# Reworked PSUM hand-offs in the 255-step Householder tridiagonalisation loop: row broadcasts, squared norm and history copy across PE, ACT, DVE

A Trainium2 kernel in raw Bass, reviewed for correctness before it was run.

## The reference

~~~python
import numpy as np
import jax
import jax.numpy as jnp
def _softmax(x, axis=-1):
    return jax.nn.softmax(x, axis=axis)
def _gelu(x):
    return jax.nn.gelu(x, approximate=True)
def _silu(x):
    return jax.nn.silu(x)
def _sigmoid(x):
    return jax.nn.sigmoid(x)
def _layernorm(x, axis=-1, eps=1e-05):
    m = jnp.mean(x, axis=axis, keepdims=True)
    v = jnp.var(x, axis=axis, keepdims=True)
    return (x - m) / jnp.sqrt(v + eps)
def _scatter_add(tgt, idx, src, axis=0):
    return tgt.at[idx].add(src)
def _segment_sum(src, seg, n):
    return jax.ops.segment_sum(src, seg, n)
kernel_name = 'mk_adj_preln_d2_adj_r2_e2e5a5'
def setup_inputs(seed: int=0):
    np.random.seed(seed)
    _w = jnp.asarray
    def _rec_inputs():
        import jax
        import jax.numpy as jnp
        _gk = jax.random.key(seed)
        x = -0.0003929 + 0.9999 * jax.random.normal(jax.random.fold_in(_gk, 1), (32, 256, 128), jnp.float32)
        _a = jax.random.bernoulli(jax.random.fold_in(_gk, 2), 0.015625, (256, 256))
        _a = jnp.logical_or(_a, jnp.swapaxes(_a, -1, -2))
        _a = jnp.logical_or(_a, jnp.eye(256, dtype=bool))
        _af = _a.astype(jnp.float32)
        _d = jnp.maximum(_af.sum(-1), 1.0) ** (-0.5)
        _af = _af * _d[..., :, None] * _d[..., None, :]
        adj = _af
        return (x, adj)
    x, adj = _rec_inputs()
    def _L0_gnn_setup():
        import jax, jax.numpy as jnp
        import numpy as np
        B, N, D_IN, HID, D_OUT = (64, 512, 128, 128, 128)
        key = jax.random.key(seed)
        kf, ka, kw1, kw2 = jax.random.split(key, 4)
        features = jax.random.normal(kf, (B, N, D_IN), dtype=jnp.float32)
        A = jax.random.uniform(ka, (N, N), dtype=jnp.float32)
        A = 0.5 * (A + A.T)
        lim1 = float(np.sqrt(6.0 / (D_IN + HID)))
        lim2 = float(np.sqrt(6.0 / (HID + D_OUT)))
        W1 = jax.random.uniform(kw1, (D_IN, HID), minval=-lim1, maxval=lim1, dtype=jnp.float32)
        b1 = jnp.zeros((HID,), jnp.float32)
        W2 = jax.random.uniform(kw2, (HID, D_OUT), minval=-lim2, maxval=lim2, dtype=jnp.float32)
        b2 = jnp.zeros((D_OUT,), jnp.float32)
        return {'features': features, 'A': A, 'W1': W1, 'b1': b1, 'W2': W2, 'b2': b2}
    _L0_gnn_all = _L0_gnn_setup()
    _L0_gnn_in = {k: v for k, v in _L0_gnn_all.items() if k in ('W1', 'b1', 'W2', 'b2')}
    del _L0_gnn_all
    def _L1_gnn_setup():
        import jax, jax.numpy as jnp
        import numpy as np
        B, T, D, H = (64, 1024, 128, 128)
        MAX_SKIP = 4
        def _lstm_last(Wih, Whh, bih, bhh, xs):
            N, _, Hd = xs.shape
            bias = bih + bhh
            def step(carry, x_t):
                h, c = carry
                g = x_t @ Wih.T + h @ Whh.T + bias
                i, f, gg, o = jnp.split(g, 4, axis=-1)
                c = jax.nn.sigmoid(f) * c + jax.nn.sigmoid(i) * jnp.tanh(gg)
                h = jax.nn.sigmoid(o) * jnp.tanh(c)
                return ((h, c), None)
            init = (jnp.zeros((N, Hd), xs.dtype), jnp.zeros((N, Hd), xs.dtype))
            (h_last, _), _ = jax.lax.scan(step, init, jnp.swapaxes(xs, 0, 1))
            return h_last
        key = jax.random.key(seed)
        ks = jax.random.split(key, 8)
        s = 0.05
        x = jax.random.normal(ks[0], (B, T, D), jnp.float32)
        adj = jax.random.uniform(ks[1], (T, T), jnp.float32) / T
        Wg0 = jax.random.normal(ks[2], (D, H), jnp.float32) * s
        bg0 = jnp.zeros((H,), jnp.float32)
        Wg1 = jax.random.normal(ks[3], (H, H), jnp.float32) * s
        bg1 = jnp.zeros((H,), jnp.float32)
        Wih = jax.random.normal(ks[4], (MAX_SKIP, 4 * H, H), jnp.float32) * s
        Whh = jax.random.normal(ks[5], (MAX_SKIP, 4 * H, H), jnp.float32) * s
        bih = jax.random.normal(ks[6], (MAX_SKIP, 4 * H), jnp.float32) * s
        bhh = jax.random.normal(ks[7], (MAX_SKIP, 4 * H), jnp.float32) * s
        return dict(x=x, adj=adj, Wg0=Wg0, bg0=bg0, Wg1=Wg1, bg1=bg1, Wih=Wih, Whh=Whh, bih=bih, bhh=bhh)
    _L1_gnn_all = _L1_gnn_setup()
    _L1_gnn_in = {k: v for k, v in _L1_gnn_all.items() if k in ('Wg0', 'bg0', 'Wg1', 'bg1', 'Wih', 'Whh', 'bih', 'bhh')}
    del _L1_gnn_all
    return {'x': x, 'adj': adj, 'L0_gnn_W1': _L0_gnn_in['W1'], 'L0_gnn_b1': _L0_gnn_in['b1'], 'L0_gnn_W2': _L0_gnn_in['W2'], 'L0_gnn_b2': _L0_gnn_in['b2'], 'L1_gnn_Wg0': _L1_gnn_in['Wg0'], 'L1_gnn_bg0': _L1_gnn_in['bg0'], 'L1_gnn_Wg1': _L1_gnn_in['Wg1'], 'L1_gnn_bg1': _L1_gnn_in['bg1'], 'L1_gnn_Wih': _L1_gnn_in['Wih'], 'L1_gnn_Whh': _L1_gnn_in['Whh'], 'L1_gnn_bih': _L1_gnn_in['bih'], 'L1_gnn_bhh': _L1_gnn_in['bhh']}
def reference(x, adj, L0_gnn_W1, L0_gnn_b1, L0_gnn_W2, L0_gnn_b2, L1_gnn_Wg0, L1_gnn_bg0, L1_gnn_Wg1, L1_gnn_bg1, L1_gnn_Wih, L1_gnn_Whh, L1_gnn_bih, L1_gnn_bhh):
    import jax
    import jax.numpy as jnp
    def _L0_gnn_ref(features, A, W1, b1, W2, b2):
        import jax, jax.numpy as jnp
        import numpy as np
        B, N, D_IN, HID, D_OUT = (64, 512, 128, 128, 128)
        deg = jnp.sum(A, axis=0) + jnp.sum(A, axis=1) - jnp.diagonal(A)
        d_inv_sqrt = jnp.where(deg > 0, jax.lax.rsqrt(deg), 0.0)
        L = jnp.diag(deg) - A
        L_norm = d_inv_sqrt[:, None] * L * d_inv_sqrt[None, :]
        _, U = jnp.linalg.eigh(L_norm)
        agg = jnp.einsum('mn,bnd->bmd', U.T, features)
        h = jax.nn.relu(agg @ W1 + b1)
        out = h @ W2 + b2
        return jnp.einsum('nm,bmd->bnd', U, out)
    def _L1_gnn_ref(x, adj, Wg0, bg0, Wg1, bg1, Wih, Whh, bih, bhh):
        import jax, jax.numpy as jnp
        import numpy as np
        B, T, D, H = (64, 1024, 128, 128)
        MAX_SKIP = 4
        def _lstm_last(Wih, Whh, bih, bhh, xs):
            N, _, Hd = xs.shape
            bias = bih + bhh
            def step(carry, x_t):
                h, c = carry
                g = x_t @ Wih.T + h @ Whh.T + bias
                i, f, gg, o = jnp.split(g, 4, axis=-1)
                c = jax.nn.sigmoid(f) * c + jax.nn.sigmoid(i) * jnp.tanh(gg)
                h = jax.nn.sigmoid(o) * jnp.tanh(c)
                return ((h, c), None)
            init = (jnp.zeros((N, Hd), xs.dtype), jnp.zeros((N, Hd), xs.dtype))
            (h_last, _), _ = jax.lax.scan(step, init, jnp.swapaxes(xs, 0, 1))
            return h_last
        h = jax.nn.relu(jnp.einsum('ts,bsh->bth', adj, x @ Wg0 + bg0))
        h = jax.nn.relu(jnp.einsum('ts,bsh->bth', adj, h @ Wg1 + bg1))
        Bv, Tv, Hd = h.shape
        for p in range(1, MAX_SKIP + 1):
            nw = Tv // p
            wins = h[:, :nw * p, :].reshape(Bv * nw, p, Hd)
            last = _lstm_last(Wih[p - 1], Whh[p - 1], bih[p - 1], bhh[p - 1], wins)
            idx = jnp.arange(nw) * p + (p - 1)
            h = h.at[:, idx, :].set(last.reshape(Bv, nw, Hd))
        return h
    h = jnp.maximum(_layernorm(x, axis=-1), 0.0)
    x = x + _L0_gnn_ref(h, adj, L0_gnn_W1, L0_gnn_b1, L0_gnn_W2, L0_gnn_b2)
    h = jnp.maximum(_layernorm(x, axis=-1), 0.0)
    x = x + _L1_gnn_ref(h, adj, L1_gnn_Wg0, L1_gnn_bg0, L1_gnn_Wg1, L1_gnn_bg1, L1_gnn_Wih, L1_gnn_Whh, L1_gnn_bih, L1_gnn_bhh)
    return x
_drawn_inputs = setup_inputs
def setup_inputs(seed=0):
    import zlib
    import numpy as np
    out = dict(_drawn_inputs(seed))
    spreads = {'L0_gnn_b1': (0.0, 0.1),
     'L0_gnn_b2': (0.0, 0.1),
     'L1_gnn_bg0': (0.0, 0.8),
     'L1_gnn_bg1': (0.0, 0.8)}
    factors = {'L1_gnn_Wg0': 8.0,
     'L1_gnn_Wg1': 8.0,
     'L1_gnn_Wih': 7.944,
     'L1_gnn_Whh': 8.0,
     'L1_gnn_bih': 3.172,
     'L1_gnn_bhh': 3.219}
    for name, (base, spread) in spreads.items():
        noise = np.random.default_rng([zlib.crc32(name.encode()), seed]).standard_normal(out[name].shape)
        drawn = base * np.exp(spread * noise) if base else spread * noise
        out[name] = jnp.asarray(drawn.astype(out[name].dtype))
    for name, factor in factors.items():
        out[name] = (out[name] * factor).astype(out[name].dtype)
    return out
~~~

## The kernel before

This version failed with a data race:

~~~text
PsumBankConflict: PSUM bank conflict (core 0): DVE READ(bank4) and the earlier PE WRITE(bank4) both use PSUM bank 4, partitions 0-31, and nothing orders them: the earlier instruction is PE instruction #17 and engine DVE is only synchronized with PE instructions through #16. Two engines may not access one 2048-byte PSUM bank within the same 32-partition quadrant at the same time, reads included and whether or not their bytes overlap (here partitions 0-127 on PE and 0-127 on DVE): the bank is one single-ported RAM per partition and the hardware does not arbitrate. On trn2 the NEFF runs to completion and NRT reports TRAINIUM_NC_ERROR_TYPE_PSUM_COLLISION (NRT_EXEC_COMPLETED_WITH_ERR, code 1004), a colliding read can return corrupted data and a colliding Activation or DVE write is mostly dropped; measured for every pairing of a PE write, an Activation read or write and a DVE read or write in one block, clean across quadrants and across banks. Order the two with a semaphore wait, or put them on different banks. (neuron-cc's scheduler fences such pairs, in a pass concourse does not run; Tile serializes the accesses to each PSUM bank.)
Prior Instruction I-6599 :  PE Matmult out=[dt.float32@bank4_set+128:[[512, 128], [1, 128]]] in=[dt.float32@ident_set:[[512, 128], [1, 128]], dt.float32@O_set+5120:[[8192, 128], [0, 128]]] start_tensor_calc=True stop_tensor_calc=True is_transpose=True tile_size=(128, 128) tile_position=(0, 0)  update:S[xrow_ready]++1
[cut]
~~~

Parts that the change does not touch are left out, as marked.

~~~python
from contextlib import ExitStack
import concourse.bass as bass
from concourse import mybir
F32 = mybir.dt.float32
BF16 = mybir.dt.bfloat16
ALU = mybir.AluOpType
ACT = mybir.ActivationFunctionType
AX = mybir.AxisListType
P = 128
TINY = 1e-30
E2_MIN = 1e-20
SEED = 1e-15
BIG = 1e15
MINOR_MIN = 1e-25
EPS = 1e-5
N_SKIP = 4
GATE = {"i": 0, "f": 1, "g": 2, "o": 3}
def gnn_kernel(nc, x, adj, W1, b1, W2, b2, Wg0, bg0, Wg1, bg1, Wih, Whh, bih, bhh, out):
    BATCH, N, D = x.shape
    NB = N // P
    K = N - 1
    WIDE_STEPS = P - 1
    CH = 16
    STEPS = N // 2
    ROWS = P // 2
    LANES = N // ROWS
    NCH = STEPS // CH
    WIDTH = (64, 128, 64)
    PTS = max(WIDTH)
    FINE = PTS // LANES
    SPAN = 4.0
    SWEEPS = len(WIDTH)
    CUTS = N // 16 - 1
    PAIRS = BATCH // 2
    GROUPS = BATCH // 4
    SLOTS = 4
    PHASE = {p: [(p, t, None) for t in range(p)] for p in range(2, N_SKIP + 1)}
    PHASE[1] = [(1, 0, 0), (1, 0, 1)]
    SETS = PAIRS // SLOTS
    UNITS = []
# ... lines 41 to 45 left out
    NU = len(UNITS)
    W3 = N // 3
    SIX = ((W3 + 1) // 2, W3 // 2)
    assert D == P and NB == 2
    with ExitStack() as ctx:
        def sb(name, shape, dt=F32):
            return ctx.enter_context(nc.sbuf_tensor(name, shape, dt))
        def sem(name):
            return ctx.enter_context(nc.semaphore(name))
        bank = [ctx.enter_context(nc.psum_tensor(f"bank{i}", [P, 512], F32)) for i in range(8)]
# ... lines 56 to 61 left out
        X = sb("X", [P, NB, BATCH, D])
        H = sb("H", [P, NB, BATCH, D])
        O = sb("O", [P, NB, BATCH, D])
        W1s = sb("W1s", [P, D]); W2s = sb("W2s", [P, D]); Wg0s = sb("Wg0s", [P, D]); Wg1s = sb("Wg1s", [P, D])
        bias_col = sb("bias_col", [P, 2])
        bias_row = sb("bias_row", [1, 2, D])
        gate_in = sb("gate_in", [P, 2, N_SKIP, 4]); gate_b = sb("gate_b", [P, N_SKIP, 4])
        Wl = sb("Wl", [P, 2, N_SKIP, 4, D])
        WlT = sb("WlT", [P, 2, N_SKIP, 4, D])
        adj_sb = sb("adj_sb", [P, NB, N]); adjT = sb("adjT", [P, NB, N])
        rowsum_T = sb("rowsum_T", [1, N])
        stats = sb("stats", [P, NB, BATCH, 6]); mv = sb("mv", [P, NB, BATCH, 2]); rstd = sb("rstd", [P, NB, BATCH])
        stats2 = sb("stats2", [P, NB, BATCH, 6]); mv2 = sb("mv2", [P, NB, BATCH, 2]); rstd2 = sb("rstd2", [P, NB, BATCH])
        A = sb("A", [P, NB, N]); V = sb("V", [P, NB, N]); tmp = sb("tmp", [P, NB, N])
        deg = sb("deg", [P, 2]); rs = sb("rs", [P, 2]); dg = sb("dg", [P, 2]); dinv = sb("dinv", [P, 2]); pos = sb("pos", [P, 2])
        drow = sb("drow", [P, N]); sq = sb("sq", [P, 2])
        root = sb("root", [P, 1]); half = sb("half", [P, 1]); sg = sb("sg", [P, 1]); sqrow = sb("sqrow", [P, N])
        NG = sb("NG", [P, N, 2]); RC = sb("RC", [P, N, 2]); sh = sb("sh", [P, N])
        junk2 = sb("junk2", [P, 2, N])
        y = sb("y", [P, 2]); ym = sb("ym", [P, 2]); tm = sb("tm", [P, 2]); pc = sb("pc", [P, 2]); ncp = sb("ncp", [P, 2])
        xm = sb("xm", [P, 2]); cx = sb("cx", [P, 2]); zc = sb("zc", [P, 2]); vt = sb("vt", [P, 2])
        gqn = sb("gqn", [P, 1]); kc = sb("kc", [P, 1]); wk = sb("wk", [P, 1])
        Vh = sb("Vh", [P, NB, N]); VT = sb("VT", [P, NB, N]); sc = sb("sc", [P, N])
        Gs = sb("Gs", [P, NB, N]); Pm = sb("Pm", [P, NB, N]); PmT = sb("PmT", [P, NB, N])
        RT = sb("RT", [P, NB, N]); MT = sb("MT", [P, NB, N]); Rm = sb("Rm", [P, NB, N])
        o_rows = O[:].rearrange("p b a d -> p (b a d)").rearrange("p (r n) -> p r n", n=N)
        RVT, QT, Yn, IP = (o_rows[:, i:i + 2] for i in (24, 26, 28, 30))
        QTp = PmT
        dbc = sb("dbc", [P, N]); ne2 = sb("ne2", [P, N + 1])
        gl = sb("gl", [P, N]); gh = sb("gh", [P, N]); off = sb("off", [P, N]); bnd = sb("bnd", [P, 8])
        lam = sb("lam", [P, PTS]); pa = sb("pa", [P, PTS]); pm = sb("pm", [P, PTS]); pr = sb("pr", [P, PTS])
        sgn = sb("sgn", [P, CH + 1, PTS], BF16); chg = sb("chg", [P, CH, PTS], BF16)
        unit_row = ones[:, 0:PTS]
        shift_sum = sb("shift_sum", [P, PTS + 1])
        R = o_rows[:, 18:22].rearrange("p r n -> p (r n)").rearrange("p (b k j) -> p b k j", b=NB, j=2)
# ... lines 97 to 105 left out
        SEGS = 4 * (N // CH)
# ... lines 107 to 116 left out
        Zk, U, UT = Gs, A, V
        cut = {n: sb(f"cut_{n}", [P, 2, CUTS]) for n in ("e", "sg", "t", "a", "b", "g", "ok", "st", "w")}
        b16 = sb("b16", [P, 2, 16]); b32 = sb("b32", [P, 2, 8]); b64 = sb("b64", [P, 2, 4]); b128 = sb("b128", [P, 2, 2])
        pick = sb("pick", [P, 2, 8]); sig = sb("sig", [P, 2]); s1 = sb("s1", [P, 2]); s2 = sb("s2", [P, 2])
        w_rows = Wl[:].rearrange("p i k g d -> p (i k g d)").rearrange("p (r n) -> p r n", n=512)
        aggs, hid = w_rows[:, 0:2], w_rows[:, 2:4]
        b2bc = sb("b2bc", [P, D]); bg0m = sb("bg0m", [P, NB, D]); bg1m = sb("bg1m", [P, N])
        bg1row = sb("bg1row", [1, D])
        third = Wl[:].rearrange("p i k g d -> p (i k g d)")[:, 0:2 * 3 * 2 * SLOTS * W3].rearrange("p (e t a w) -> p e t a w", e=2, t=3, a=2 * SLOTS)
        HT = O[:].rearrange("p b a d -> p (b a d)").rearrange("p (a n) -> p a n", n=N)
        h_rows = H[:].rearrange("p b a d -> p (b a d)").rearrange("p (r n) -> p r n", n=N)
        gates = h_rows[:, 0:4 * SLOTS].rearrange("p (q g) n -> p q g n", g=4)
        cell, hst, ig, tc = (h_rows[:, (4 + i) * SLOTS:(5 + i) * SLOTS] for i in range(4))
        S = {n: sem(n) for n in """x_in adj_in w_in b_in lw_in consts dve_link colsum deg_rdy root0 diag_rdy drow_rdy lap_rdy
            lt_rdy adjT_rdy adjT_cp wlt_ps wlt_cp biases
            x_ready xrow_ready sig_act sig_ready root_ready g1_ready y_part y01_ready y0_ready y1_ready half_ready pb_ready p_ready c_ready
            xm_ready ym_ready vt_ready v_ready kc_ready ncp_ready t_ready s_ready prow_ready cx_ready gq_ready w_ready z_ready a_half upd0 upd1 s_hist d0_ready seed_rdy half_upd
            ln_stats ln_root ln_rstd ln_norm
            wy_act wy_pool wy_pe poly_half sgn_ready chg_ready sweep_ps sweep_used ends_in ends_ps down_cp loc_in loc_ps sgn_carry
            z_norm z_root z_signed zt_ps zt_cp u_ps u_cp
            hT_ps hT_cp hw_ps hw_cp l0_agg l0_hids l1_y_ps l1_z_ps l0_o l0_os l0_y l0_x ln2_stats ln2_root ln2_norm ln2_relu
            l1_agg l1_aggs l1_y l1_ys l1_agg2 l1_agg2s l1_z l1_zs bgm_ps
            third_rdy gate_ps gate_act cell_rdy tanh_rdy h_rdy ig_rdy tr_ps out_add out_dma""".split()}
        block = ctx.enter_context(nc.Block())
        def halves(t):
            return t.rearrange("p (b n) -> p b n", b=NB)
        def rows_done(k, b):
            return 2 * k + b + 1 if k < P - 1 else P - 1 + k + 1
        def window(c, p, t, part):
            if part is not None:
                return HT[:, 2 * c + part:2 * c + part + 1, :]
            if p == 2:
                return HT[:, 2 * c:2 * c + 2, t * P:(t + 1) * P]
            if p == 3:
                q = c % SLOTS
                return third[:, c // SLOTS % 2, t, 2 * q:2 * q + 2, :]
            o = (t % 2) * P
            return HT[:, 2 * c:2 * c + 2, o + t // 2:o + P:2]
        def sixth(rows, t, s):
            r, i = (3 * s + t) % 2, (3 * s + t) // 2
            return HT[:, rows, r * P + i:r * P + i + 3 * (SIX[s] - 1) + 1:3]
        def gate_at(p, q, i):
            n = 256 if p == 1 else 2 * (N // p)
            if p == 4:
                return bank[2 * q][:, n * i:n * (i + 1)]
            return bank[2 * q + i // 2][:, 256 * (i % 2):256 * (i % 2) + n]
        @block.sync
        def _(sp):
            sp.dma_start(adj_sb[:], adj.rearrange("(b p) n -> p b n", p=P)).then_inc(S["adj_in"], 16)
            xv = x.rearrange("a (p b) d -> p b a d", b=NB)
# ... lines 167 to 186 left out
        @block.gpsimd
        def _(pool):
            g = nc.gpsimd
            for t, val in ((ident, 0.0), (ones, 1.0), (below, 1.0)):
# ... lines 191 to 196 left out
            for t, val in ((NG, 0.0), (RC, -1.0), (V, 0.0), (sgn, 1.0)):
                g.memset(t[:], val).then_inc(S["consts"], 1)
            g.iota(fine[:], pattern=[[1, FINE]], base=0, channel_multiplier=0, allow_small_or_imprecise_dtypes=True).then_inc(S["consts"], 1)
            g.iota(tau_row[:], pattern=[[2 * ROWS, LANES], [0, 2], [2, ROWS]], base=1 - N, channel_multiplier=0, allow_small_or_imprecise_dtypes=True).then_inc(S["consts"], 1)
            for i, o in enumerate((0, ROWS)):
                pool.wait_ge(S["consts"], 11 + 2 * i)
                g.iota(grid[o:o + ROWS], pattern=[[1, WIDTH[0]]], base=0, channel_multiplier=WIDTH[0], allow_small_or_imprecise_dtypes=True).then_inc(S["consts"], 1)
                pool.wait_ge(S["consts"], 12 + 2 * i)
                g.iota(tau_col[o:o + ROWS], pattern=[[2 * ROWS, LANES]], base=1 - N, channel_multiplier=2, allow_small_or_imprecise_dtypes=True).then_inc(S["consts"], 1)
            pool.wait_ge(S["consts"], 15)
            for o in range(2):
# ... lines 208 to 212 left out
            for k in range(K):
                c0 = k + 1
                b0 = 0 if k < P - 1 else 1
                w = 2 - b0
                pb = NG[:, k, 0:1]
                x, bs = R[:, b0:2, k, 0], slice(b0, 2)
                last = k + 1 == K
                pool.wait_ge(S["x_ready"], k + 1)
                if not last:
                    g.tensor_tensor(xm[:, bs], x, below[:, bs, c0], ALU.mult).then_inc(S["xm_ready"], 1)
                    pool.wait_ge(S["y1_ready"], k + 1)
                    if b0 == 0:
                        pool.wait_ge(S["y0_ready"], k + 1)
                    g.tensor_tensor(ym[:, bs], y[:, bs], below[:, bs, c0], ALU.mult).then_inc(S["ym_ready"], 1)
                    pool.wait_ge(S["c_ready"], k + 1)
                    g.tensor_tensor(kc[:], pb, RC[:, k, 1:2], ALU.mult).then_inc(S["kc_ready"], 1)
                else:
                    pool.wait_ge(S["pb_ready"], k + 1)
                g.tensor_tensor(vt[:, bs], ident[:, bs, c0], pb.to_broadcast([P, w]), ALU.mult).then_inc(S["vt_ready"], 1)
                pool.wait_ge(S["vt_ready"], k + 1)
                g.tensor_tensor(V[:, bs, k], x, vt[:, bs], ALU.subtract).then_inc(S["v_ready"], 1)
            def wy(i):
                act, me = S["wy_act"], S["wy_pool"]
                if i == 0:
# ... lines 237 to 272 left out
                        ins = g.tensor_copy(third[:, gr % 2, t, :, s * SIX[0]:s * SIX[0] + SIX[s]], sixth(rows, t, s))
                ins.then_inc(S["third_rdy"], 1)
        @block.scalar
        def _(act):
            a = nc.scalar.activation
            act.wait_ge(S["adjT_rdy"], 1)
            for j in range(NB):
                a(adjT[:, j].rearrange("p (r b i) -> p b i r", r=2, b=NB), bank[6][:, j * N:(j + 1) * N].rearrange("p (b i r) -> p b i r", b=NB, r=2),
                  ACT.Copy).then_inc(S["adjT_cp"], 1)
            act.wait_ge(S["deg_rdy"], 1)
            a(sq[:], deg[:], ACT.Sqrt).then_inc(S["root0"], 1)
            for k in range(K):
                c0 = k + 1
                bs = slice(0 if k < P - 1 else 1, 2)
                last = k + 1 == K
                if k < P - 1:
                    act.wait_ge(S["xrow_ready"], rows_done(k, 1))
                    a(sqrow[:, c0:N], bank[4 - k % 2][:, c0:N], ACT.Square, accum_out=sg[:]).then_inc(S["sig_act"], 1)
                    act.wait_ge(S["sig_act"], k + 1)
                    a(root[:], sg[:], ACT.Sqrt, scale=4.0).then_inc(S["root_ready"], 1)
                else:
                    act.wait_ge(S["sig_ready"], k + 1 - (P - 1))
                    a(root[:], bank[0][:, 0:1], ACT.Sqrt, scale=4.0).then_inc(S["root_ready"], 1)
                if not last:
                    act.wait_ge(S["p_ready"], k + 1)
                    act.wait_ge(S["c_ready"], k + 1)
                    a(ncp[:, bs], pc[:, bs], ACT.Identity, scale=RC[:, k, 1:2]).then_inc(S["ncp_ready"], 1)
                act.wait_ge(S["s_ready"], k + 1)
                a(sh[:, k:k + 1], bank[7 if k % 2 == 0 else 1][:, 0:1], ACT.Copy).then_inc(S["s_hist"], 1)
                if k == P + 64:
                    act.wait_ge(S["ln_stats"], 1)
                    a(rstd[:], mv[:, :, :, 1], ACT.Sqrt).then_inc(S["ln_root"], 1)
            act.wait_ge(S["c_ready"], K)
            a(sc[:], RC[:, :, 1], ACT.Sqrt, scale=-1.0).then_inc(S["wy_act"], 1)
            def evac(dst, src, scale=1.0):
                a(dst[:], halves(bank[src][:]), ACT.Copy, scale=scale).then_inc(S["wy_act"], 1)
            def wy(i):
                if 1 <= i <= 21:
                    act.wait_ge(S["wy_pe"], i)
                if i == 1:
                    evac(Gs, 1); evac(VT, 2)
                elif i == 2:
                    evac(PmT, 1)
# ... lines 316 to 365 left out
            act.wait_ge(S["z_norm"], 1)
            a(zn[:], ssq[:], ACT.Sqrt).then_inc(S["z_root"], 1)
            act.wait_ge(S["zt_ps"], 1)
            a(Zk[:], halves(bank[1][:]), ACT.Copy).then_inc(S["zt_cp"], 1)
# ... lines 370 to 373 left out
            for c in range(PAIRS + 5):
# ... lines 375 to 379 left out
                if c >= 4 and c % 2 == 0 and (c - 4) // 2 < GROUPS:
                    gr = (c - 4) // 2
                    act.wait_ge(S["ln2_stats"], gr + 1)
                    a(rstd2[:, :, 4 * gr:4 * gr + 4], mv2[:, :, 4 * gr:4 * gr + 4, 1], ACT.Sqrt).then_inc(S["ln2_root"], 1)
                if c >= 6 and c % 2 == 0:
                    gr = (c - 6) // 2
# ... lines 386 to 399 left out
            for u in range(NU + 1):
# ... lines 401 to 412 left out
                if u:
# ... lines 414 to 416 left out
                    a(tc[:, q, 0:n], cell[:, q, 0:n], ACT.Tanh).then_inc(S["tanh_rdy"], 1)
        @block.tensor
        def _(pe):
            mm = nc.tensor.matmul
            idf = ident[:, 0, 0:P]
            def mm256(dst, L, R):
                for m in range(NB):
                    for b in range(NB):
                        last = mm(bank[dst][:, m * N:(m + 1) * N], L[:, b, m * P:(m + 1) * P], R[:, b, :], start=(b == 0), stop=(b == 1))
                return last
            def tr256(dst, src):
                for b in range(NB):
                    for j in range(NB):
                        last = nc.tensor.transpose(bank[dst][:, j * N + b * P:j * N + (b + 1) * P], src[:, b, j * P:(j + 1) * P], idf)
                return last
            pe.wait_ge(S["adj_in"], 16)
            pe.wait_ge(S["consts"], 5)
            for b in range(NB):
                for j in range(NB):
                    last = nc.tensor.transpose(bank[6][:, j * N + b * P:j * N + (b + 1) * P], adj_sb[:, b, j::NB], idf)
            last.then_inc(S["adjT_rdy"], 1)
            for j in range(NB):
                for b in range(NB):
                    last = mm(bank[0][:, j:j + 1], adj_sb[:, b, j * P:(j + 1) * P], ones[:, 0:1], start=(b == 0), stop=(b == 1))
            last.then_inc(S["colsum"], 1)
            pe.wait_ge(S["diag_rdy"], 1)
            for b in range(NB):
                last = mm(bank[1][:, 0:N], ones[:], tmp[:, b, :], start=(b == 0), stop=(b == 1))
            last.then_inc(S["drow_rdy"], 1)
            pe.wait_ge(S["lap_rdy"], 1)
            tr256(2, A).then_inc(S["lt_rdy"], 1)
            pe.wait_ge(S["half_upd"], 1)
            pe.wait_ge(S["consts"], 21)
            mm(bank[2][:, 0:1], ident[:, 0, 0:1].to_broadcast([P, P]), A[:, 0, 0:1], start=True, stop=True).then_inc(S["d0_ready"], 1)
            for k in range(K):
                c0 = k + 1
                bl = (0, 1) if k < P - 1 else (1,)
                last = k + 1 == K
                xb, sb_ = bank[4 - k % 2], bank[7 if k % 2 == 0 else 1]
                pe.wait_ge(S["x_ready"], k + 1)
                for b in bl:
                    nc.tensor.transpose(xb[:, b * P:(b + 1) * P], R[:, b, k, 0:1].to_broadcast([P, P]), idf).then_inc(S["xrow_ready"], 1)
                if k < P - 1:
                    if k:
                        pe.wait_ge(S["upd1"], k)
                    mm(bank[6][:, 0:1], A[:, 1, 0:P], R[:, 1, k, 0:1], start=True, stop=True).then_inc(S["y01_ready"], 1)
                else:
                    mm(bank[0][:, 0:1], R[:, 1, k, 0:1].to_broadcast([P, P]), R[:, 1, k, 0:1], start=True, stop=True).then_inc(S["sig_ready"], 1)
                if k >= 2:
                    pe.wait_ge(S["s_hist"], k - 1)
                pe.wait_ge(S["y1_ready"], k + 1)
                ins = mm(sb_[:, 0:2], y[:, 1:2].to_broadcast([P, P]), R[:, 1, k, :], start=True, stop=(k >= P - 1))
                if k < P - 1:
                    pe.wait_ge(S["y0_ready"], k + 1)
                    ins = mm(sb_[:, 0:2], y[:, 0:1].to_broadcast([P, P]), R[:, 0, k, :], start=False, stop=True)
                ins.then_inc(S["s_ready"], 1)
                if not last:
                    pe.wait_ge(S["p_ready"], k + 1)
                    for b in bl:
                        nc.tensor.transpose(bank[5][:, b * P:(b + 1) * P], pc[:, b:b + 1].to_broadcast([P, P]), idf).then_inc(S["prow_ready"], 1)
            def wy(i):
                act, pool, me = S["wy_act"], S["wy_pool"], S["wy_pe"]
                if i == 1:
                    pe.wait_ge(pool, 1)
                    mm256(1, Vh, Vh)
                    tr256(2, Vh).then_inc(me, 1)
                elif i == 2:
                    pe.wait_ge(act, 3)
                    pe.wait_ge(pool, 2)
                    tr256(1, Pm).then_inc(me, 1)
                elif i <= 16:
                    r = (i - 3) // 2
                    if i % 2 == 1:
                        pe.wait_ge(act, 4 + 3 * r)
                        mm256(1, PmT, Pm)
# ... lines 492 to 511 left out
            for s in range(SWEEPS):
                w = WIDTH[s]
                for c in range(NCH):
# ... lines 515 to 517 left out
                    if 22 <= u < 24:
                        for q in range(4):
# ... lines 520 to 524 left out
                            for gt in range(4):
                                last = nc.tensor.transpose(bank[4 + q % 2][:, gt * P:(gt + 1) * P], Wl[:, u - 22, q, gt], idf)
                            last.then_inc(S["wlt_ps"], 1)
                    if c == 0 and s:
                        pe.wait_ge(S["sweep_used"], s)
                    for h in range(2):
                        pe.wait_ge(S["chg_ready"], 2 * u + h + 1)
                        n = 512 // w
                        for o in range(8 * h, 8 * h + 8, n):
                            last = mm(bank[0][:], fold[:].rearrange("p a r -> p (a r)"), chg[:, o:o + n, 0:w], start=(c == 0 and o == 0), stop=(c == NCH - 1 and o == 16 - n))
                        last.then_inc(S["sweep_ps"], 1)
                pe.wait_ge(S["ends_in"], s + 1)
                for o in range(2):
                    last = mm(bank[6 + o][:, 0:2 * w], sel[:, o].rearrange("p a r -> p (a r)"), poly[:, 0:2, 0:w], start=True, stop=True)
                last.then_inc(S["ends_ps"], 1)
                if s == 0:
                    pe.wait_ge(S["loc_in"], 1)
                    for j in range(LANES):
                        mm(bank[7][:, j * P:j * P + w + 1], ind0[0:ROWS, j * P:(j + 1) * P], shift_sum[0:ROWS, 0:w + 1], start=True, stop=True)
                        last = mm(bank[7][:, j * P + w + 1:j * P + w + 2], ind1[0:ROWS, j * P:(j + 1) * P], ones[0:ROWS, 0:1], start=True, stop=True)
                    last.then_inc(S["loc_ps"], 1)
            pe.wait_ge(S["ln_norm"], NB * BATCH)
# ... lines 547 to 549 left out
            for c in range(PAIRS + 1):
                if c < PAIRS:
                    if c >= 2:
                        pe.wait_ge(S["hT_cp"], c - 1)
                    for j in range(4):
                        last = nc.tensor.transpose(bank[2 + c % 2][:, j * P:(j + 1) * P], H[:, j % 2, 2 * c + j // 2, :], idf)
                    last.then_inc(S["hT_ps"], 1)
                if c >= 1:
# ... lines 558 to 561 left out
                    for j in range(4):
                        last = mm(bank[4 + e % 2][:, j * P:(j + 1) * P], aggs[:, e % 2, j * P:(j + 1) * P], W1s[:], start=True, stop=True)
                    last.then_inc(S["hw_ps"], 1)
            pe.wait_ge(S["hw_cp"], PAIRS)
            pe.wait_ge(S["w_in"], 64)
            pe.wait_ge(S["b_in"], 16 * 7)
            pe.wait_ge(S["down_cp"], SWEEPS)
            mm(bank[6][:, 0:D], ones[0:1, :], bias_row[:, 0, :], start=True, stop=True)
            for b in range(NB):
                last = mm(bank[6][0:1, N:2 * N], ones[:, 0:1], adjT[:, b, :], start=(b == 0), stop=(b == 1))
            last.then_inc(S["bgm_ps"], 1)
            pe.wait_ge(S["biases"], 2)
            for b in range(NB):
                mm(bank[5][:, b * P:(b + 1) * P], rowsum_T[:, b * P:(b + 1) * P], bias_row[:, 1, :], start=True, stop=True)
            mm(bank[5][:, N:2 * N], bg1row[:], rowsum_T[:], start=True, stop=True).then_inc(S["bgm_ps"], 1)
            pe.wait_ge(S["z_signed"], 1)
            for j in range(2):
                for b in range(NB):
                    last = nc.tensor.transpose(bank[1][:, b * N + j * P:b * N + (j + 1) * P], z[:, j, b * P:(b + 1) * P], idf)
            last.then_inc(S["zt_ps"], 1)
            pe.wait_ge(S["zt_cp"], 1)
            pe.wait_ge(S["wy_pool"], 14)
            mm256(2, QTp, Zk).then_inc(S["u_ps"], 1)
            mm256(3, Zk, QTp).then_inc(S["u_ps"], 1)
            def aggregate(dst, c, M):
                for a_ in range(2):
                    for b in range(NB):
# ... lines 589 to 630 left out
            for c in range(PAIRS + 1):
# ... lines 632 to 636 left out
                if c >= 1:
                    e = c - 1
                    pe.wait_ge(S["l1_agg2s"], e + 1)
                    if e >= 2:
                        pe.wait_ge(S["l1_zs"], e - 1)
                    mm(bank[6 + e % 2][:], Wg1s[:], aggs[:, e % 2], start=True, stop=True).then_inc(S["l1_z_ps"], 1)
            def give_back(c, dst):
                for a_ in range(2):
                    for b in range(NB):
# ... lines 646 to 648 left out
            for u, (gr, (p, t, part), q) in enumerate(UNITS):
# ... lines 650 to 661 left out
                for gt in ("f", "i", "g", "o"):
                    if gt == "f" and t == 0:
                        continue
                    i = GATE[gt]
                    last = mm(gate_at(p, q, i), WlT[:, 0, p - 1, i, :], window(c, p, t, part), start=True, stop=(t == 0))
                    if t:
                        last = mm(gate_at(p, q, i), WlT[:, 1, p - 1, i, :], hst[:, q, 0:n], start=False, stop=True)
                last.then_inc(S["gate_ps"], 1)
                if (p, t) == (4, 1) and gr:
# ... lines 671 to 677 left out
        def _(dve):
            v = nc.vector
            n_link = [0]
            def link(ins):
                n_link[0] += 1
                ins.then_inc(S["dve_link"], 1)
                dve.wait_ge(S["dve_link"], n_link[0])
            def mark(ins):
                n_link[0] += 1
                return ins.then_inc(S["dve_link"], 1)
            tt, ts, stt = v.tensor_tensor, v.tensor_scalar, v.scalar_tensor_tensor
            dve.wait_ge(S["adj_in"], 16)
# ... lines 690 to 717 left out
            NORM_AT = P
            halves_done = [0]
            def norm1(k, h):
                n = 2 * (k - NORM_AT) + h
                b, i = divmod(n % (NB * BATCH), BATCH)
                if n < 0:
                    return
                if n == 0:
                    dve.wait_ge(S["x_in"], 32)
# ... lines 727 to 736 left out
                elif 140 <= n < 204:
                    b, i = divmod(n - 140, BATCH)
                    if n == 140:
                        dve.wait_ge(S["ln_rstd"], 1)
                    ts(H[:, b, i], X[:, b, i], mv[:, b, i, 0:1], stats[:, b, i, 0:1], ALU.subtract, ALU.mult).then_inc(S["ln_norm"], 1)
            link(tt(R[:, :, 0, 0], A[:, :, 0], below[:, :, 0], ALU.mult))
            dve.wait_ge(S["seed_rdy"], 1)
            tt(R[:, :, 0, 0], R[:, :, 0, 0], tmp[:, :, 1], ALU.add).then_inc(S["x_ready"], 1)
            for k in range(K):
                c0 = k + 1
                b0 = 0 if k < P - 1 else 1
                bl, bs, w = range(b0, 2), slice(b0, 2), 2 - b0
                last = k + 1 == K
                xb, sb_ = bank[4 - k % 2], bank[7 if k % 2 == 0 else 1]
                x0, s_, y0_ = xb[:, c0:c0 + 1], sb_[:, 0:1], sb_[:, 1:2]
                sigma = sg[:] if b0 == 0 else bank[0][:, 0:1]
                pb, prn, nc_ = NG[:, k, 0:1], RC[:, k, 0:1], RC[:, k, 1:2]
                for b in bl:
                    e = P if b == 0 else N
                    dve.wait_ge(S["xrow_ready"], rows_done(k, b))
                    if k:
                        dve.wait_ge(S["upd1" if b else "upd0"], k)
                    v.tensor_tensor_reduce(out=junk2[:, b, c0:e], in0=A[:, b, c0:e], in1=xb[:, c0:e], scale=1.0, scalar=0.0,
                                           op0=ALU.mult, op1=ALU.add, accum_out=y[:, b:b + 1]).then_inc(S["y1_ready" if b else "y_part"], 1)
                ts(half[:], x0, 0.0, 0.5, ALU.is_lt, ALU.subtract).then_inc(S["half_ready"], 1)
                if b0 == 0:
                    dve.wait_ge(S["y01_ready"], k + 1)
                    dve.wait_ge(S["y_part"], k + 1)
                    stt(out=y[:, 0:1], in0=bank[6][:, 0:1], scalar=below[:, 0, k:k + 1], in1=y[:, 0:1], op0=ALU.mult, op1=ALU.add).then_inc(S["y0_ready"], 1)
                norm1(k, 0)
                dve.wait_ge(S["root_ready"], k + 1)
                dve.wait_ge(S["half_ready"], k + 1)
                tt(pb, root[:], half[:], ALU.mult).then_inc(S["pb_ready"], 1)
                dve.wait_ge(S["pb_ready"], k + 1)
                if not last:
                    dve.wait_ge(S["y1_ready"], k + 1)
                    if b0 == 0:
                        dve.wait_ge(S["y0_ready"], k + 1)
                    stt(out=pc[:, bs], in0=A[:, bs, c0], scalar=pb, in1=y[:, bs], op0=ALU.mult, op1=ALU.subtract, reverse1=True).then_inc(S["p_ready"], 1)
                stt(out=NG[:, k, 1:2], in0=pb, scalar=x0, in1=sigma, op0=ALU.mult, op1=ALU.subtract).then_inc(S["g1_ready"], 1)
                dve.wait_ge(S["g1_ready"], k + 1)
                v.reciprocal(RC[:, k, :], NG[:, k, :]).then_inc(S["c_ready"], 1)
                if last:
                    break
                dve.wait_ge(S["c_ready"], k + 1)
                dve.wait_ge(S["s_ready"], k + 1)
                stt(out=gqn[:], in0=prn, scalar=s_, in1=y0_, op0=ALU.mult, op1=ALU.subtract, reverse1=True).then_inc(S["gq_ready"], 1)
                dve.wait_ge(S["xm_ready"], k + 1)
                tt(cx[:, bs], xm[:, bs], nc_.to_broadcast([P, w]), ALU.mult).then_inc(S["cx_ready"], 1)
                dve.wait_ge(S["ym_ready"], k + 1)
                stt(out=tm[:, bs], in0=ym[:, bs], scalar=prn, in1=tmp[:, bs, c0 + 1], op0=ALU.mult, op1=ALU.subtract).then_inc(S["t_ready"], 1)
                dve.wait_ge(S["t_ready"], k + 1)
                dve.wait_ge(S["cx_ready"], k + 1)
                dve.wait_ge(S["gq_ready"], k + 1)
                stt(out=R[:, bs, k + 1, 0], in0=cx[:, bs], scalar=gqn[:], in1=tm[:, bs], op0=ALU.mult, op1=ALU.subtract).then_inc(S["x_ready"], 1)
                norm1(k, 1)
                todo = [b for b in bl if c0 + 1 < (P if b == 0 else N)]
                for b in todo:
                    if b == 1:
                        dve.wait_ge(S["kc_ready"], k + 1)
                        dve.wait_ge(S["prow_ready"], rows_done(k, c0 // P))
                        stt(out=wk[:], in0=bank[5][:, c0:c0 + 1], scalar=gqn[:], in1=kc[:], op0=ALU.add, op1=ALU.mult).then_inc(S["w_ready"], 1)
                    e = P if b == 0 else N
                    dve.wait_ge(S["prow_ready"], rows_done(k, b))
                    stt(out=A[:, b, c0 + 1:e], in0=bank[5][:, c0 + 1:e], scalar=cx[:, b:b + 1], in1=A[:, b, c0 + 1:e], op0=ALU.mult, op1=ALU.add).then_inc(S["a_half"], 1)
                    halves_done[0] += 1
                dve.wait_ge(S["ncp_ready"], k + 1)
                dve.wait_ge(S["w_ready"], k + 1)
                stt(out=zc[:, bs], in0=cx[:, bs], scalar=wk[:], in1=ncp[:, bs], op0=ALU.mult, op1=ALU.subtract, reverse1=True).then_inc(S["z_ready"], 1)
                dve.wait_ge(S["z_ready"], k + 1)
                dve.wait_ge(S["a_half"], halves_done[0])
                for b in todo:
                    e = P if b == 0 else N
                    stt(out=A[:, b, c0 + 1:e], in0=xb[:, c0 + 1:e], scalar=zc[:, b:b + 1], in1=A[:, b, c0 + 1:e], op0=ALU.mult, op1=ALU.add).then_inc(S["upd1" if b else "upd0"], 1)
            dve.wait_ge(S["c_ready"], K)
            dve.wait_ge(S["s_hist"], K)
            dve.wait_ge(S["d0_ready"], 1)
            pbs, rnb2 = NG[:, :, 0], junk2[:, 0]
            v.tensor_copy(dbc[:, 0:1], bank[2][:, 0:1])
# ... lines 816 to 842 left out
            link(ts(e2mid[:], ne2[:, STEPS:STEPS + 1], bnd[:, 7:8], bnd[:, 7:8], ALU.mult, ALU.mult))
            def changes(n, w):
                dve.wait_ge(S["sgn_ready"], n + 1)
                if n % 2 == 0 and n:
# ... lines 847 to 947 left out
            dseg, nseg = (m.rearrange("p q (c i) -> p (q c) i", i=CH) for m in (dl4, nn4))
            def wide(m, i):
                return m[:, :, i:i + 1].to_broadcast([P, SEGS, 2])
            tt(term1[:, 0], wide(nseg, 0), uv[:, :, :, 0], ALU.mult)
# ... lines 952 to 1065 left out
            ins.then_inc(S["z_signed"], 1)
            def norm2(gr):
                dve.wait_ge(S["ln2_root"], gr + 1)
                link(v.reciprocal(stats2[:, :, 4 * gr:4 * gr + 4, 0], rstd2[:, :, 4 * gr:4 * gr + 4]))
# ... lines 1070 to 1074 left out
            for c in range(1, PAIRS + 2):
                if c <= PAIRS:
                    e = c - 1
                    dve.wait_ge(S["l0_o"], e + 1)
                    tt(O[:, :, 2 * e:2 * e + 2, :], bank[4 + e % 2][:].rearrange("p (a b d) -> p b a d", a=2, b=NB),
                       b2bc[:].unsqueeze(1).unsqueeze(1).to_broadcast([P, NB, 2, D]), ALU.add).then_inc(S["l0_os"], 1)
                if c >= 3 and c % 2:
                    gr = (c - 3) // 2
# ... lines 1083 to 1099 left out
            for e in range(PAIRS):
                dve.wait_ge(S["l1_y_ps"], e + 1)
                tt(H[:, :, 2 * e:2 * e + 2, :], bank[2 + e % 2][:].rearrange("p (a b d) -> p b a d", a=2, b=NB),
                   bg0m[:].unsqueeze(2).to_broadcast([P, NB, 2, D]), ALU.add).then_inc(S["l1_ys"], 1)
            for e in range(PAIRS):
                dve.wait_ge(S["l1_z_ps"], e + 1)
                tt(HT[:, 2 * e:2 * e + 2, :], bank[6 + e % 2][:].rearrange("p (a n) -> p a n", a=2),
                   bg1m[:].unsqueeze(1).to_broadcast([P, 2, N]), ALU.add).then_inc(S["l1_zs"], 1)
            def hidden(w):
                gr, (p, t, part), q = UNITS[w]
                n = 256 if p == 1 else 2 * (N // p)
# ... lines 1111 to 1123 left out
                else:
                    tt(hst[:, q, 0:n], og, th, ALU.mult).then_inc(S["h_rdy"], 1)
            def residual(c, src):
                dve.wait_ge(S["tr_ps"], c + 1)
                xs = X[:, :, 2 * c:2 * c + 2, :]
# ... lines 1129 to 1150 left out
_INS = ['x', 'adj', 'L0_gnn_W1', 'L0_gnn_b1', 'L0_gnn_W2', 'L0_gnn_b2', 'L1_gnn_Wg0', 'L1_gnn_bg0', 'L1_gnn_Wg1', 'L1_gnn_bg1',
        'L1_gnn_Wih', 'L1_gnn_Whh', 'L1_gnn_bih', 'L1_gnn_bhh']
def kernel(**inputs):
# ... lines 1154 to 1158 left out
    for name in _INS:
        a = np.ascontiguousarray(inputs[name])
        arrays[f"in_{name}"] = a
        args.append(nc.dram_tensor(f"in_{name}", a.shape, mybir.dt.from_np(a.dtype), kind="ExternalInput").ap())
    args.append(nc.dram_tensor("out_0", inputs["x"].shape, F32, kind="ExternalOutput").ap())
# ... lines 1164 to 1167 left out
~~~

## The change

The change makes each PSUM bank in the reduction loop belong to one engine at a time. Both transposes of a broadcast row now finish before a single `xrow_ready` or `prow_ready` increment releases the reader. The squared column norm moves from a ScalarE `Square` with accumulator over the row bank to a TensorE dot product into bank 0, used at every step. The `sh` copy waits until VectorE has taken its scalars from the same bank.

~~~diff
--- before.py
+++ after.py
@@ -74,9 +74,9 @@
         stats2 = sb("stats2", [P, NB, BATCH, 6]); mv2 = sb("mv2", [P, NB, BATCH, 2]); rstd2 = sb("rstd2", [P, NB, BATCH])
         A = sb("A", [P, NB, N]); V = sb("V", [P, NB, N]); tmp = sb("tmp", [P, NB, N])
         deg = sb("deg", [P, 2]); rs = sb("rs", [P, 2]); dg = sb("dg", [P, 2]); dinv = sb("dinv", [P, 2]); pos = sb("pos", [P, 2])
         drow = sb("drow", [P, N]); sq = sb("sq", [P, 2])
-        root = sb("root", [P, 1]); half = sb("half", [P, 1]); sg = sb("sg", [P, 1]); sqrow = sb("sqrow", [P, N])
+        root = sb("root", [P, 1]); half = sb("half", [P, 1]);
         NG = sb("NG", [P, N, 2]); RC = sb("RC", [P, N, 2]); sh = sb("sh", [P, N])
         junk2 = sb("junk2", [P, 2, N])
         y = sb("y", [P, 2]); ym = sb("ym", [P, 2]); tm = sb("tm", [P, 2]); pc = sb("pc", [P, 2]); ncp = sb("ncp", [P, 2])
         xm = sb("xm", [P, 2]); cx = sb("cx", [P, 2]); zc = sb("zc", [P, 2]); vt = sb("vt", [P, 2])
@@ -128,9 +128,9 @@
         gates = h_rows[:, 0:4 * SLOTS].rearrange("p (q g) n -> p q g n", g=4)
         cell, hst, ig, tc = (h_rows[:, (4 + i) * SLOTS:(5 + i) * SLOTS] for i in range(4))
         S = {n: sem(n) for n in """x_in adj_in w_in b_in lw_in consts dve_link colsum deg_rdy root0 diag_rdy drow_rdy lap_rdy
             lt_rdy adjT_rdy adjT_cp wlt_ps wlt_cp biases
-            x_ready xrow_ready sig_act sig_ready root_ready g1_ready y_part y01_ready y0_ready y1_ready half_ready pb_ready p_ready c_ready
+            x_ready xrow_ready sig_ready root_ready g1_ready y_part y01_ready y0_ready y1_ready half_ready pb_ready p_ready c_ready
             xm_ready ym_ready vt_ready v_ready kc_ready ncp_ready t_ready s_ready prow_ready cx_ready gq_ready w_ready z_ready a_half upd0 upd1 s_hist d0_ready seed_rdy half_upd
             ln_stats ln_root ln_rstd ln_norm
             wy_act wy_pool wy_pe poly_half sgn_ready chg_ready sweep_ps sweep_used ends_in ends_ps down_cp loc_in loc_ps sgn_carry
             z_norm z_root z_signed zt_ps zt_cp u_ps u_cp
@@ -139,10 +139,8 @@
             third_rdy gate_ps gate_act cell_rdy tanh_rdy h_rdy ig_rdy tr_ps out_add out_dma""".split()}
         block = ctx.enter_context(nc.Block())
         def halves(t):
             return t.rearrange("p (b n) -> p b n", b=NB)
-        def rows_done(k, b):
-            return 2 * k + b + 1 if k < P - 1 else P - 1 + k + 1
         def window(c, p, t, part):
             if part is not None:
                 return HT[:, 2 * c + part:2 * c + part + 1, :]
             if p == 2:
@@ -284,21 +282,15 @@
             for k in range(K):
                 c0 = k + 1
                 bs = slice(0 if k < P - 1 else 1, 2)
                 last = k + 1 == K
-                if k < P - 1:
-                    act.wait_ge(S["xrow_ready"], rows_done(k, 1))
-                    a(sqrow[:, c0:N], bank[4 - k % 2][:, c0:N], ACT.Square, accum_out=sg[:]).then_inc(S["sig_act"], 1)
-                    act.wait_ge(S["sig_act"], k + 1)
-                    a(root[:], sg[:], ACT.Sqrt, scale=4.0).then_inc(S["root_ready"], 1)
-                else:
-                    act.wait_ge(S["sig_ready"], k + 1 - (P - 1))
-                    a(root[:], bank[0][:, 0:1], ACT.Sqrt, scale=4.0).then_inc(S["root_ready"], 1)
+                act.wait_ge(S["sig_ready"], k + 1)
+                a(root[:], bank[0][:, 0:1], ACT.Sqrt, scale=4.0).then_inc(S["root_ready"], 1)
                 if not last:
                     act.wait_ge(S["p_ready"], k + 1)
                     act.wait_ge(S["c_ready"], k + 1)
                     a(ncp[:, bs], pc[:, bs], ACT.Identity, scale=RC[:, k, 1:2]).then_inc(S["ncp_ready"], 1)
-                act.wait_ge(S["s_ready"], k + 1)
+                act.wait_ge(S["s_ready" if last else "gq_ready"], k + 1)
                 a(sh[:, k:k + 1], bank[7 if k % 2 == 0 else 1][:, 0:1], ACT.Copy).then_inc(S["s_hist"], 1)
                 if k == P + 64:
                     act.wait_ge(S["ln_stats"], 1)
                     a(rstd[:], mv[:, :, :, 1], ACT.Sqrt).then_inc(S["ln_root"], 1)
@@ -454,15 +446,17 @@
                 last = k + 1 == K
                 xb, sb_ = bank[4 - k % 2], bank[7 if k % 2 == 0 else 1]
                 pe.wait_ge(S["x_ready"], k + 1)
                 for b in bl:
-                    nc.tensor.transpose(xb[:, b * P:(b + 1) * P], R[:, b, k, 0:1].to_broadcast([P, P]), idf).then_inc(S["xrow_ready"], 1)
+                    ins = nc.tensor.transpose(xb[:, b * P:(b + 1) * P], R[:, b, k, 0:1].to_broadcast([P, P]), idf)
+                ins.then_inc(S["xrow_ready"], 1)
+                for b in bl:
+                    ins = mm(bank[0][:, 0:1], R[:, b, k, 0:1].to_broadcast([P, P]), R[:, b, k, 0:1], start=(b == bl[0]), stop=(b == 1))
+                ins.then_inc(S["sig_ready"], 1)
                 if k < P - 1:
                     if k:
                         pe.wait_ge(S["upd1"], k)
                     mm(bank[6][:, 0:1], A[:, 1, 0:P], R[:, 1, k, 0:1], start=True, stop=True).then_inc(S["y01_ready"], 1)
-                else:
-                    mm(bank[0][:, 0:1], R[:, 1, k, 0:1].to_broadcast([P, P]), R[:, 1, k, 0:1], start=True, stop=True).then_inc(S["sig_ready"], 1)
                 if k >= 2:
                     pe.wait_ge(S["s_hist"], k - 1)
                 pe.wait_ge(S["y1_ready"], k + 1)
                 ins = mm(sb_[:, 0:2], y[:, 1:2].to_broadcast([P, P]), R[:, 1, k, :], start=True, stop=(k >= P - 1))
@@ -472,9 +466,10 @@
                 ins.then_inc(S["s_ready"], 1)
                 if not last:
                     pe.wait_ge(S["p_ready"], k + 1)
                     for b in bl:
-                        nc.tensor.transpose(bank[5][:, b * P:(b + 1) * P], pc[:, b:b + 1].to_broadcast([P, P]), idf).then_inc(S["prow_ready"], 1)
+                        ins = nc.tensor.transpose(bank[5][:, b * P:(b + 1) * P], pc[:, b:b + 1].to_broadcast([P, P]), idf)
+                    ins.then_inc(S["prow_ready"], 1)
             def wy(i):
                 act, pool, me = S["wy_act"], S["wy_pool"], S["wy_pe"]
                 if i == 1:
                     pe.wait_ge(pool, 1)
@@ -748,13 +743,13 @@
                 bl, bs, w = range(b0, 2), slice(b0, 2), 2 - b0
                 last = k + 1 == K
                 xb, sb_ = bank[4 - k % 2], bank[7 if k % 2 == 0 else 1]
                 x0, s_, y0_ = xb[:, c0:c0 + 1], sb_[:, 0:1], sb_[:, 1:2]
-                sigma = sg[:] if b0 == 0 else bank[0][:, 0:1]
+                sigma = bank[0][:, 0:1]
                 pb, prn, nc_ = NG[:, k, 0:1], RC[:, k, 0:1], RC[:, k, 1:2]
+                dve.wait_ge(S["xrow_ready"], k + 1)
                 for b in bl:
                     e = P if b == 0 else N
-                    dve.wait_ge(S["xrow_ready"], rows_done(k, b))
                     if k:
                         dve.wait_ge(S["upd1" if b else "upd0"], k)
                     v.tensor_tensor_reduce(out=junk2[:, b, c0:e], in0=A[:, b, c0:e], in1=xb[:, c0:e], scale=1.0, scalar=0.0,
                                            op0=ALU.mult, op1=ALU.add, accum_out=y[:, b:b + 1]).then_inc(S["y1_ready" if b else "y_part"], 1)
@@ -790,15 +785,14 @@
                 dve.wait_ge(S["gq_ready"], k + 1)
                 stt(out=R[:, bs, k + 1, 0], in0=cx[:, bs], scalar=gqn[:], in1=tm[:, bs], op0=ALU.mult, op1=ALU.subtract).then_inc(S["x_ready"], 1)
                 norm1(k, 1)
                 todo = [b for b in bl if c0 + 1 < (P if b == 0 else N)]
+                dve.wait_ge(S["prow_ready"], k + 1)
                 for b in todo:
                     if b == 1:
                         dve.wait_ge(S["kc_ready"], k + 1)
-                        dve.wait_ge(S["prow_ready"], rows_done(k, c0 // P))
                         stt(out=wk[:], in0=bank[5][:, c0:c0 + 1], scalar=gqn[:], in1=kc[:], op0=ALU.add, op1=ALU.mult).then_inc(S["w_ready"], 1)
                     e = P if b == 0 else N
-                    dve.wait_ge(S["prow_ready"], rows_done(k, b))
                     stt(out=A[:, b, c0 + 1:e], in0=bank[5][:, c0 + 1:e], scalar=cx[:, b:b + 1], in1=A[:, b, c0 + 1:e], op0=ALU.mult, op1=ALU.add).then_inc(S["a_half"], 1)
                     halves_done[0] += 1
                 dve.wait_ge(S["ncp_ready"], k + 1)
                 dve.wait_ge(S["w_ready"], k + 1)
~~~

## The check

The check is the build for the chip, then a run in the instruction-level simulator with its race detector on. The run must end, and the outputs must be finite and agree with the reference within bounds. The ways it can end:

A. it passes
B. a data race: two accesses to the same memory (SBUF, PSUM or DRAM) that nothing orders, a PSUM bank conflict among them
C. a semaphore race: a wait that different increments can meet, or an increment or clear that is not ordered with a wait and can change what the wait sees
D. deadlock or hang: instructions wait on each other for ever, whether the build finds the cycle, the simulator stops, or the run times out
E. NaN or inf turns up in an output or on the way
F. wrong values: finite, but they differ from the reference by more than the check allows
G. a read of memory that was never written or still holds another tile's data, or an access out of bounds
H. the build refuses the kernel: no space, an operand or instruction that the hardware rules do not allow, or a check of the builder such as low-precision accumulation
I. the chip stops the program with an error

## The review, before the run

The old failure was DVE reading bank 4 after the first of two transposes, while PE wrote the second. As the Trainium skill's "PSUM — Partial Sum Buffer" page states, two engines may not touch one bank and quadrant together, reads included. Every loop bank therefore needs a full order.

**Banks 4/3 (`xb`).**
- PE increments `xrow_ready` once, after the last transpose. DVE waits `k + 1` before either `tensor_tensor_reduce`.
- ACT no longer reads this bank, so the ACT/DVE read pair is gone.
- PE rewrites a bank at k+2. `x_ready` for k+2 is produced in DVE step k+1, after that step waited on the `upd0`/`upd1` updates of step k.
- `upd0` gets 126 increments (k=0..125), and its largest wait is 126 at k=126.

**Bank 0 (`sigma`).**
- PE writes at every step and ACT waits `sig_ready >= k+1`.
- DVE reads it in the `g1_ready` instruction, after waiting `root_ready`. ACT's read is therefore complete and PE's write is covered transitively.
- The next PE write waits `x_ready`, which DVE issues after both reads.
- The column sums left in bank 0 before the loop feed `deg`, which the first `x_ready` depends on. The earlier reuse, now k=0 instead of k=127, looks safe, although the reading lines are not shown.

**Bank 5 (`prow`).**
- There is one increment per non-last step, and one DVE wait of `k + 1` before `todo`.
- That wait covers both halves, which `wk` and the b=1 update need.
- The rewrite waits `p_ready` of the next step. DVE issues that after its `w_ready` and `a_half` waits.

**Banks 7/1 (`sb_`).**
- ACT's copy now waits `gq_ready`, so it follows DVE's read of `s_` and `y0_`.
- `gq_ready` is not raised on the last step because DVE breaks first. The code falls back to `s_ready` there, and DVE does not read bank 7 in that step.
- PE reuse waits `s_hist >= k-1`, which means the copy of step k-2 is done.

**Bank 6 (`y01`).** PE writes after `x_ready`. DVE's previous read precedes that increment.

**Deadlock.**
- ACT waits in the order `sig_ready`, `p_ready`, `c_ready`, `gq_ready`.
- `gq_ready` needs `root_ready` and `s_ready`, and ACT has already issued the root. PE's `s_hist` wait is two steps old, so no cycle forms.
- At k=P+64 the added wait precedes `ln_stats`. DVE raises `gq_ready` before `norm1(k, 1)`, so that point does not block either.

**Accumulation.** The sigma pair uses `start=(b == bl[0])`, `stop=(b == 1)`. With one block both flags are true. No other group is open in bank 0.

**Values.**
- The old square summed columns `c0:N`; the matmul sums all rows of `R[:, b, k, 0]`.
- `xm` and `ym` are masked by `below[:, bs, c0]`, and the seed column appears to sit at the next pivot row. Rows before the pivot are then zero and the sums agree.
- The old code already used this dot product for k >= P-1.

**Operand rule.** In `in0=pb, scalar=x0, in1=sigma` only one tensor input is in PSUM. The skill page does not count pointer scalars.

**Removed names.** `rows_done`, `sg`, `sqrow` and `sig_act` have no remaining visible use. A use in an omitted line would stop the build.

**Least trusted place.** The earlier run stopped at k=0, so nothing later has been shown clean of bank conflicts. The readers of banks 0, 6 and 7 around the sweeps (`sweep_used`, `down_cp`, `loc_ps`) and of bank 6 for `biases` lie in omitted lines. Two engines could still read one bank there. The visible later stages alternate whole banks and signal after the last write, for example `hT_ps`, `hw_ps`, `l1_z_ps` and `gate_ps`.

Chances: A 0.67, B 0.20, C 0.01, D 0.02, E 0.01, F 0.05, G 0.01, H 0.02, I 0.01.

Forecast: A

## The result

The version failed with a data race.

~~~text
RaceCondition: Single-core race (core 0)
WRITE(vt) without proper synchronization with prior op READ(vt) which is Pool instruction #31, but this WRITE is only synchronized with Pool instructions through #30.
Prior Instruction I-158 :  PL TensorTensor wait:S[vt_ready]>=1 out=[dt.float32@V_set:[[512, 128], [256, 2]]] in=[dt.float32@O_set+4608:[[8192, 128], [512, 2]], dt.float32@vt_set:[[2, 128], [1, 2]]] op=AluOpType.subtract  update:S[v_ready]++1
Current Instruction I-166 :  PL TensorTensor out=[dt.float32@vt_set:[[2, 128], [1, 2]]] in=[dt.float32@ident_set+2:[[512, 128], [256, 2]], dt.float32@NG_set+2:[[512, 128], [0, 2]]] op=AluOpType.mult  update:S[vt_ready]++1
~~~

## The repair

A later version passed the same check. Against the failing version:

~~~diff
--- before.py
+++ after.py
@@ -220,18 +220,20 @@
                     g.tensor_tensor(xm[:, bs], x, below[:, bs, c0], ALU.mult).then_inc(S["xm_ready"], 1)
                     pool.wait_ge(S["y1_ready"], k + 1)
                     if b0 == 0:
                         pool.wait_ge(S["y0_ready"], k + 1)
                     g.tensor_tensor(ym[:, bs], y[:, bs], below[:, bs, c0], ALU.mult).then_inc(S["ym_ready"], 1)
                     pool.wait_ge(S["c_ready"], k + 1)
                     g.tensor_tensor(kc[:], pb, RC[:, k, 1:2], ALU.mult).then_inc(S["kc_ready"], 1)
                 else:
                     pool.wait_ge(S["pb_ready"], k + 1)
+                if k:
+                    pool.wait_ge(S["v_ready"], k)
                 g.tensor_tensor(vt[:, bs], ident[:, bs, c0], pb.to_broadcast([P, w]), ALU.mult).then_inc(S["vt_ready"], 1)
                 pool.wait_ge(S["vt_ready"], k + 1)
                 g.tensor_tensor(V[:, bs, k], x, vt[:, bs], ALU.subtract).then_inc(S["v_ready"], 1)
             def wy(i):
                 act, me = S["wy_act"], S["wy_pool"]
                 if i == 0:
                     pool.wait_ge(act, 1)
                     pool.wait_ge(S["v_ready"], K)
                     for b in range(NB):
@@ -773,23 +775,23 @@
                 v.reciprocal(RC[:, k, :], NG[:, k, :]).then_inc(S["c_ready"], 1)
                 if last:
                     break
                 dve.wait_ge(S["c_ready"], k + 1)
                 dve.wait_ge(S["s_ready"], k + 1)
                 stt(out=gqn[:], in0=prn, scalar=s_, in1=y0_, op0=ALU.mult, op1=ALU.subtract, reverse1=True).then_inc(S["gq_ready"], 1)
                 dve.wait_ge(S["xm_ready"], k + 1)
                 tt(cx[:, bs], xm[:, bs], nc_.to_broadcast([P, w]), ALU.mult).then_inc(S["cx_ready"], 1)
                 dve.wait_ge(S["ym_ready"], k + 1)
-                stt(out=tm[:, bs], in0=ym[:, bs], scalar=prn, in1=tmp[:, bs, c0 + 1], op0=ALU.mult, op1=ALU.subtract).then_inc(S["t_ready"], 1)
+                stt(out=tm[:, bs], in0=ym[:, bs], scalar=prn, in1=tmp[:, bs, c0 + 1], op0=ALU.mult, op1=ALU.add).then_inc(S["t_ready"], 1)
                 dve.wait_ge(S["t_ready"], k + 1)
                 dve.wait_ge(S["cx_ready"], k + 1)
                 dve.wait_ge(S["gq_ready"], k + 1)
-                stt(out=R[:, bs, k + 1, 0], in0=cx[:, bs], scalar=gqn[:], in1=tm[:, bs], op0=ALU.mult, op1=ALU.subtract).then_inc(S["x_ready"], 1)
+                stt(out=R[:, bs, k + 1, 0], in0=cx[:, bs], scalar=gqn[:], in1=tm[:, bs], op0=ALU.mult, op1=ALU.subtract, reverse1=True).then_inc(S["x_ready"], 1)
                 norm1(k, 1)
                 todo = [b for b in bl if c0 + 1 < (P if b == 0 else N)]
                 dve.wait_ge(S["prow_ready"], k + 1)
                 for b in todo:
                     if b == 1:
                         dve.wait_ge(S["kc_ready"], k + 1)
                         stt(out=wk[:], in0=bank[5][:, c0:c0 + 1], scalar=gqn[:], in1=kc[:], op0=ALU.add, op1=ALU.mult).then_inc(S["w_ready"], 1)
                     e = P if b == 0 else N
                     stt(out=A[:, b, c0 + 1:e], in0=bank[5][:, c0 + 1:e], scalar=cx[:, b:b + 1], in1=A[:, b, c0 + 1:e], op0=ALU.mult, op1=ALU.add).then_inc(S["a_half"], 1)
~~~

## Which parts matter

Each of these was run through the same check:

- only the part of the repair at lines 229 to 229 (from `g.tensor_tensor(vt[:, bs], ident[:, bs, c0], pb.to_broadcast([P, w]), `) of the failing version: gave wrong values ("output 0 (32, 256, 128): relative error 4.612e-01 (under 2e-2 is asked for); farthest at (31, 12, 66): -5.9441680908203125 for -1.9334099292755127")
- only the part of the repair at lines 782 to 782 (from `stt(out=tm[:, bs], in0=ym[:, bs], scalar=prn, in1=tmp[:, bs, c0 + 1], `) of the failing version: failed with a data race, as before
- only the part of the repair at lines 786 to 786 (from `stt(out=R[:, bs, k + 1, 0], in0=cx[:, bs], scalar=gqn[:], in1=tm[:, bs`) of the failing version: failed with a data race, as before
- the repair without its part at lines 229 to 229 (from `g.tensor_tensor(vt[:, bs], ident[:, bs, c0], pb.to_broadcast([P, w]), `) of the failing version: failed with a data race, as before
- the repair without its part at lines 782 to 782 (from `stt(out=tm[:, bs], in0=ym[:, bs], scalar=prn, in1=tmp[:, bs, c0 + 1], `) of the failing version: gave wrong values ("output 0 (32, 256, 128): relative error 5.262e-01 (under 2e-2 is asked for); farthest at (15, 129, 49): -1.4902924299240112 for 3.538573741912842")
- the repair without its part at lines 786 to 786 (from `stt(out=R[:, bs, k + 1, 0], in0=cx[:, bs], scalar=gqn[:], in1=tm[:, bs`) of the failing version: gave wrong values ("output 0 (32, 256, 128): relative error 4.671e-01 (under 2e-2 is asked for); farthest at (18, 199, 49): -3.4424774646759033 for 0.7864397168159485")

## Why

**The race.** The lines are in the Pool loop, outside the diff under review:

`g.tensor_tensor(vt[:, bs], ident[:, bs, c0], pb.to_broadcast([P, w]), ALU.mult).then_inc(S["vt_ready"], 1)`
`g.tensor_tensor(V[:, bs, k], x, vt[:, bs], ALU.subtract).then_inc(S["v_ready"], 1)`

There is one `vt` buffer, rewritten every trip. The message's offsets give the trips. The prior instruction writes `V_set` at offset 0 and waits `vt_ready>=1`, so it is k=0. The current one reads `ident_set+2` (c0 = 2) and `NG_set+2` (pair 1), so it is k=1. The write of `vt` at k=1 must follow the read of `vt` at k=0.

Nothing orders them. In the loop lines shown no engine waits on `v_ready`; its one visible wait is `pool.wait_ge(S["v_ready"], K)` after the loop. DVE waits on `xm_ready`, `ym_ready` and `kc_ready`, and Pool issues all three before the `vt` write of the same trip. So `x_ready >= 2` or `c_ready >= 2` at k=1 proves at most that `kc` of k=0 finished. Pool's own wait on `vt_ready` adds the `vt` write itself. The `V` subtract comes next, and nothing covers it. This agrees with "synchronized with Pool instructions through #30" while the read is #31.

The diff did not create this. The previous version has the same Pool lines, but its run stopped in k=0: the named transpose reads `O_set+5120`, which is 4608 + 512, that is `R[:, 1, 0, 0]`. That it would also have raced here follows from the code, not run. The run now gets past that conflict, and the repair leaves the PSUM edits as they are.

**The repair of the race.** `if k: pool.wait_ge(S["v_ready"], k)` before the `vt` write. `v_ready` rises once per trip, so at trip k the value k means that trip k-1 has finished reading `vt`. It is a true order, and it cannot block, because Pool has already issued that subtract. The runs agree: this part alone removes the race, and the repair without it races as before.

**A second fault behind the first.** With only the wait added, the values are wrong (relative error 4.612e-01). The other two repaired lines concern this and have nothing to do with the race.

Since H x = pb·e, the next column is H·y/pb. Below the pivot that is `ym*prn + cx*(prn*s - y0)`. The code's `gqn` is `y0 - prn*s` (`reverse1=True`), so the column is C = `ym*prn - cx*gqn`. The failing lines give `cx*gqn - (ym*prn - tmp)` = tmp − C. The first column is built as masked column plus `tmp[:, :, 1]`, so C + tmp is wanted. With the wait in place, all four sign choices were run:

- tmp − C: wrong, 4.612e-01.
- −C − tmp (without the change at line 786): wrong, 4.671e-01.
- C − tmp (without the change at line 782): wrong, 5.262e-01.
- C + tmp (the full repair): passes.

Where `x0` is not zero, negating x leaves the reflector unchanged but flips the sign of `pb`, which is stored in `NG`. That would explain why the sign of C matters. Why the sign of `tmp` matters is not settled, since the lines that fill it are not shown. Nor is it shown which later line turns either sign into the error.

## On a chip

Harm from the race is not shown. The Trainium skill's "GPSIMD Engine Reference" documents stale reads when a Pool instruction reads partitions that a different core wrote; here each core overwrites `vt` only in its own partitions, with three Pool instructions and several waits in between. The sign fault behind it would give wrong numbers on a chip too; that rests on the arithmetic of the code and on the simulator runs.

## The review in hindsight

The review forecast A and gave B 0.20, for bank conflicts in omitted lines; the fault was in lines in full view. The narrowing came at "Every loop bank therefore needs a full order": it then ordered only PSUM banks. It did not trace the rewrites of the loop's SBUF buffers such as `vt`, which the change did not touch.

It noted "The earlier run stopped at k=0, so nothing later has been shown clean of bank conflicts", but drew too little from it. Nothing later had been shown clean of any race, so the untouched Pool lines were as untested as the rest.

One question per single-copy buffer would have shown it: what waits for the last reader before the rewrite? For `xm`, `ym` and `kc` the reader is DVE, and a later DVE semaphore releases Pool. For `vt` the reader is Pool itself, its increment is `v_ready`, and no wait on `v_ready` stands in the loop.

"Values" compared the squared norms and the masks but did not expand the recurrence for `R[:, bs, k + 1, 0]`. Setting tmp − C beside the initial `ALU.add` of `tmp` would have shown a sign mismatch. F got 0.05; it was not the first failure, but it was the next.

The PSUM orders it traced in the loop held: the later version passes with those edits unchanged.

## What to carry to other kernels

When a run stopped early on one race, treat every loop-carried buffer as unchecked from that point on, in SBUF as well as PSUM, including lines the change leaves alone. For each single-copy buffer, find the increment of the last reader on each engine and a wait that covers it, directly or through a later increment, before the next write; a compute reader on the writer's own engine needs such a wait or an explicit drain too under this check, and an increment that nobody waits on within the loop is a sign to look for. Clearing a race proves nothing about values: here a sign error that took two changed lines to mend stood behind it.
